# A change to a kernel

A Trainium2 kernel in raw Bass. Each change is traced through the code before it is run; then its result is given, and at the end why.

## The inputs

From the reference program:

~~~python
kernel_name = 'mk_seq_postln_d1_jaxref_r4_96a1fb'
_drawn_inputs = setup_inputs
def setup_inputs(seed: int=0):
    np.random.seed(seed)
    _w = jnp.asarray
    def _L0_attn_setup():
        import jax, jax.numpy as jnp
        import numpy as np
        B, T, D, H = (4, 512, 256, 16)
        HD = D // H
        NEG = -np.finfo(np.float32).max
        key = jax.random.key(seed)
        ks = jax.random.split(key, 9)
        s = 1.0 / np.sqrt(D)
        return {'x': jax.random.normal(ks[0], (B, T, D), jnp.float32), 'wq': jax.random.normal(ks[1], (D, D), jnp.float32) * s, 'bq': jax.random.normal(ks[2], (D,), jnp.float32) * 0.02, 'wk': jax.random.normal(ks[3], (D, D), jnp.float32) * s, 'bk': jax.random.normal(ks[4], (D,), jnp.float32) * 0.02, 'wv': jax.random.normal(ks[5], (D, D), jnp.float32) * s, 'bv': jax.random.normal(ks[6], (D,), jnp.float32) * 0.02, 'wo': jax.random.normal(ks[7], (D, D), jnp.float32) * s, 'bo': jax.random.normal(ks[8], (D,), jnp.float32) * 0.02}
    _L0_attn_in = _L0_attn_setup()
    def _L0_ffn_setup():
        import jax, jax.numpy as jnp
        import numpy as np
        D_MODEL = 256
        D_FF = 1024
        NUM_EXPERTS = 8
        B, N = (16, 256)
        key = jax.random.key(seed)
        ks = jax.random.split(key, 7)
        s_in = 1.0 / np.sqrt(D_MODEL)
        s_ff = 1.0 / np.sqrt(D_FF)
        return {'x': jax.random.normal(ks[0], (B, N, D_MODEL), dtype=jnp.float32), 'Wr': jax.random.uniform(ks[1], (D_MODEL, NUM_EXPERTS), jnp.float32, -s_in, s_in), 'br': jax.random.uniform(ks[2], (NUM_EXPERTS,), jnp.float32, -s_in, s_in), 'W1': jax.random.uniform(ks[3], (NUM_EXPERTS, D_MODEL, D_FF), jnp.float32, -s_in, s_in), 'b1': jax.random.uniform(ks[4], (NUM_EXPERTS, D_FF), jnp.float32, -s_in, s_in), 'W2': jax.random.uniform(ks[5], (NUM_EXPERTS, D_FF, D_MODEL), jnp.float32, -s_ff, s_ff), 'b2': jax.random.uniform(ks[6], (NUM_EXPERTS, D_MODEL), jnp.float32, -s_ff, s_ff)}
    _L0_ffn_in = _L0_ffn_setup()
    _d = {'L0_attn_x': _L0_attn_in['x'], 'L0_attn_wq': _L0_attn_in['wq'], 'L0_attn_bq': _L0_attn_in['bq'], 'L0_attn_wk': _L0_attn_in['wk'], 'L0_attn_bk': _L0_attn_in['bk'], 'L0_attn_wv': _L0_attn_in['wv'], 'L0_attn_bv': _L0_attn_in['bv'], 'L0_attn_wo': _L0_attn_in['wo'], 'L0_attn_bo': _L0_attn_in['bo'], 'L0_ffn_Wr': _L0_ffn_in['Wr'], 'L0_ffn_br': _L0_ffn_in['br'], 'L0_ffn_W1': _L0_ffn_in['W1'], 'L0_ffn_b1': _L0_ffn_in['b1'], 'L0_ffn_W2': _L0_ffn_in['W2'], 'L0_ffn_b2': _L0_ffn_in['b2']}
    _x0 = _d['L0_attn_x']
    _d['L0_attn_x'] = jax.random.normal(jax.random.fold_in(jax.random.key(seed), 1), (4, 1024, 256), dtype=_x0.dtype)
    del _x0
    return _d
def setup_inputs(seed=0):
    import zlib
    import numpy as np
    out = dict(_drawn_inputs(seed))
    spreads = {}
    factors = {'L0_attn_bq': 8.0,
     'L0_attn_bk': 64.0,
     'L0_attn_bo': 2.962,
     'L0_ffn_b1': 4.001,
     'L0_ffn_b2': 3.171,
     'L0_attn_bv': 2.737}
    for name, (base, spread) in spreads.items():
        noise = np.random.default_rng([zlib.crc32(name.encode()), seed]).standard_normal(out[name].shape)
        drawn = base * np.exp(spread * noise) if base else spread * noise
        out[name] = jnp.asarray(drawn.astype(out[name].dtype))
    for name, factor in factors.items():
        out[name] = (out[name] * factor).astype(out[name].dtype)
    return out
~~~

## The kernel

This version passes the check below. Parts that the changes do not touch are left out, as marked.

~~~python
from contextlib import ExitStack
import concourse.bass as bass
from concourse import mybir
F32 = mybir.dt.float32
F32R = mybir.dt.float32r
BF16 = mybir.dt.bfloat16
U32 = mybir.dt.uint32
ALU = mybir.AluOpType
ACT = mybir.ActivationFunctionType
AX_X = mybir.AxisListType.X
P = 128
HD = 16
G = 4
BANK = 512
PARTS = 3
EPS = 1e-5
MASKED = -3.0e38
DMA_DONE = 16
ROWS3 = 3 * HD
ROWS2 = ROWS3 + 2 * HD
ROWS = ROWS2 + HD
ROWS_MAX = ROWS + PARTS
EXP_UNITS = [
    [(0, 0, 4, 0)], [(0, 4, 4, 0)], [(1, 4, 4, 0)], [(2, 4, 4, 0)], [(3, 4, 4, 0)], [(4, 4, 4, 0)],
    [(1, 1, 3, 0), (7, 7, 1, 3)], [(3, 3, 1, 0), (5, 5, 3, 1)], [(2, 2, 2, 0), (6, 6, 2, 2)],
]
MAX_UNITS = [
    [(4, 0, 4, 0)], [(5, 0, 4, 0)], [(6, 0, 4, 0)], [(7, 0, 4, 0)], [(3, 0, 4, 0)], [(7, 4, 4, 0)],
    [(2, 0, 3, 0), (4, 4, 1, 3)], [(0, 0, 1, 0), (6, 4, 3, 1)], [(1, 0, 2, 0), (5, 4, 2, 2)],
]
UNITS = len(EXP_UNITS)
PARTIAL_OF_BLOCK, TAKES, PARTIALS = [], [[] for _ in MAX_UNITS], 0
# ... lines 33 to 35 left out
        for i, k0, count, at in segments:
# ... lines 37 to 40 left out
SLOTS = UNITS * G
MAX_SLOTS = 31
NEAR = 60
class Signal:
    def __init__(self, sem, by=1):
        self.sem, self.by, self.count = sem, by, 0
    def mark(self, at):
        self.count += self.by
        return (self, self.count, at)
class Queue:
    def __init__(self, price, latency):
        self.ops, self.waited, self.clock, self.price, self.latency = [], {}, 0.0, price, latency
    def wait(self, *tokens):
        for token in tokens:
            if token is None:
                continue
            signal, value, at = token
            self.clock = max(self.clock, at)
            if self.waited.get(signal, 0) < value:
                self.waited[signal] = value
                self.ops.append((None, signal.sem, value, None, None))
    def do(self, method, *args, signal=None, ns=None, **kw):
        self.ops.append((method, args, kw, signal and signal.sem, signal and signal.by))
        self.clock += self.price(args, kw) if ns is None else ns
        return signal.mark(self.clock + self.latency) if signal else None
    def play(self, engine):
        for method, a, b, sem, by in self.ops:
            if method is None:
                engine.wait_ge(a, b)
            else:
                made = method(*a, **b)
                if sem is not None:
                    made.then_inc(sem, by)
def columns(args, kw):
    found = [a for a in (*args[:2], kw.get("out"), kw.get("in_"), kw.get("in0")) if isinstance(a, bass.AP)]
    return max(a.free_size() for a in found)
def pe_price(args, kw):
    moving = args[2]
    passes = 4 if moving.dtype == F32 and args[0].free_size() > P else 1
    return passes * (moving.free_size() / 2.4 + 3)
def act_price(args, kw):
    return 60 + columns(args, kw) / 1.2 + (93 if "bias" in kw else 0)
def dve_price(args, kw):
    return 66 + columns(args, kw) / 0.96
def pool_price(args, kw):
    return 90 + columns(args, kw) * (1.2 if "pattern" in kw else 2.2)
def dma_price(args, kw):
    return 620
def post_ln_layer(nc, x, xT, wq, wk, wv, bqkT, bv, wo, bo, wr, br, w1, b1T, w2, b2, out):
    B, T, D = x.shape
    E, _, F = w1.shape
    C = T // P
    M = D // P
    FC = F // P
    H = D // HD
    GROUPS = H // G
    PAIRS = GROUPS // 2
    HALVES = T // BANK
    CH = BANK // P
    LAST = B * GROUPS
    P_RING = 8
    STAGE_RING = 2
    LN_RING = 2
    CHUNKS = M * F // BANK
    QT = BANK // 2
    SCALE = 1.0 / float(HD) ** 0.5
    with ExitStack() as ctx:
        def sb(name, shape, dt=F32):
            return ctx.enter_context(nc.sbuf_tensor(name, shape, dt))
        def ps(name, cols=BANK):
            return ctx.enter_context(nc.psum_tensor(name, [P, cols], F32))
        def sig(name, by=1):
            return Signal(ctx.enter_context(nc.semaphore(name)), by)
# ... lines 114 to 119 left out
        bqk_sb = sb("bqk_sb", [P, 2, M])
# ... lines 121 to 126 left out
        stack_q = [sb(f"stack_q{i}", [P, G, T], BF16) for i in range(3)]
        stack_k = [sb(f"stack_k{i}", [P, G, T], BF16) for i in range(3)]
# ... lines 129 to 133 left out
        prob = [sb(f"prob{i}", [P, BANK]) for i in range(P_RING)]
# ... lines 135 to 146 left out
        stage = [sb(f"stage{i}", [P, BANK]) for i in range(STAGE_RING)]
        w1_hi, w1_lo = (sb(n, [P, M, F], F32R) for n in ("w1_hi", "w1_lo"))
        w2_hi, w2_lo = (sb(n, [P, FC, D], F32R) for n in ("w2_hi", "w2_lo"))
        hidden_hi, hidden_lo = (sb(n, [P, FC, QT], F32R) for n in ("hidden_hi", "hidden_lo"))
        ln_in = [sb(f"ln_in{i}", [P, 2, D]) for i in range(LN_RING)]
        ln_stats = [sb(f"ln_stats{i}", [P, 2, 6]) for i in range(LN_RING)]
        ln_mv = [sb(f"ln_mv{i}", [P, 2, 2]) for i in range(LN_RING)]
        ln_var = [sb(f"ln_var{i}", [P, 2]) for i in range(LN_RING)]
        ln_rstd = [sb(f"ln_rstd{i}", [P, 2]) for i in range(LN_RING)]
        minus_half = sb("minus_half", [P, 2])
        max_ps = [ps(f"max_ps{i}") for i in range(2)]
        exp_ps = [ps(f"exp_ps{i}") for i in range(2)]
        dense_ps = [ps(f"dense_ps{i}") for i in range(2)]
        o_ps = ps("o_ps", T)
        s_const = sig("s_const")
        s_ones = sig("s_ones")
        s_load = sig("s_load", DMA_DONE)
        s_xT = sig("s_xT", DMA_DONE)
        s_x = sig("s_x", DMA_DONE)
        s_bias = sig("s_bias", DMA_DONE)
        s_stage = [sig(f"s_stage{i}", DMA_DONE) for i in range(STAGE_RING)]
        s_fill = [[sig(f"s_fill{i}_{c}", DMA_DONE) for c in range(G)] for i in range(3)]
        s_maxrow = [sig(f"s_maxrow{i}", DMA_DONE) for i in range(3)]
        s_sums, s_inv = sig("s_sums", DMA_DONE), sig("s_inv", DMA_DONE)
        s_out = [sig(f"s_out{i}", DMA_DONE) for i in range(LN_RING)]
        pe_max, pe_exp, pe_pv, pe_dense = sig("pe_max"), sig("pe_exp"), sig("pe_pv"), sig("pe_dense")
        dve_max, dve_row, dve_dense = sig("dve_max"), sig("dve_row"), sig("dve_dense")
        act_exp, act_o, act_dense = sig("act_exp"), sig("act_o"), sig("act_dense")
        pool_mask, pool_dense = sig("pool_mask"), sig("pool_dense")
        pe, act, dve = Queue(pe_price, 230), Queue(act_price, 70), Queue(dve_price, 70)
        pool, sp = Queue(pool_price, 100), Queue(dma_price, 1900)
        TE, VE, SE, GE, DMA = nc.tensor, nc.vector, nc.scalar, nc.gpsimd, nc.sync
        one = pool.do(GE.memset, identity[:, :], 0.0, signal=s_const)
        pool.do(GE.memset, causal[:, :], 0.0, signal=s_const)
        pool.do(GE.memset, inv_rows[:, :], 0.0, signal=s_const)
        pool.do(GE.memset, minus_half[:, :], -0.5, signal=s_const)
        zeroed = pool.do(GE.memset, v_ones[:, :, :, :], 1.0, signal=s_const)
        pool.wait(zeroed)
        t = pool.do(GE.affine_select, out=identity[:, :], in_=identity[:, :], compare_op=ALU.not_equal,
                    fill=1.0, base=0, pattern=[[-1, P]], channel_multiplier=1, signal=s_const)
        pool.do(GE.affine_select, out=causal[:, BANK - P:], in_=causal[:, BANK - P:], compare_op=ALU.is_ge,
                fill=MASKED, base=0, pattern=[[-1, P]], channel_multiplier=1, signal=s_const)
        constants = pool.do(GE.memset, ones[:, :], 1.0, signal=s_const)
        for i in range(3):
            ones_rows = dve.do(VE.memset, stack_k[i][ROWS:ROWS_MAX, :, :], 1.0, signal=s_ones)
        def load(dst, src):
            return sp.do(DMA.dma_start, dst, src, signal=s_load)
        def load_xT(b):
            sp.wait(xT_read[0])
            return sp.do(DMA.dma_start, xT_sb[:, :, :], xT[b].rearrange("(m p) t -> p m t", p=P), signal=s_xT)
        xT_read = [None]
        xT_loaded = [None] * B
        xT_loaded[0] = load_xT(0)
        for dst, src in ((wq_sb, wq), (wk_sb, wk)):
            load(dst[:, :, :], src.rearrange("(m p) n -> p m n", p=P))
        qk_weights = load(bqk_sb[:, :, :], bqkT)
        load(wv_sb[:, :, :], wv.rearrange("(m p) n -> p m n", p=P))
        load(bv_sb[:, :], bv.partition_broadcast(P))
        load(wo_sb[:, :, :], wo.rearrange("(m p) n -> p m n", p=P))
        load(bo_sb[:, :], bo.partition_broadcast(P))
        load(wr_sb[:, :, :], wr.rearrange("(m p) n -> p m n", p=P))
        weights = load(br_sb[:, :], br)
        qk_weights = weights
        bank_read = [None, None]
        bank_open = [False, False]
        banks_taken = [0]
        def bank_ready():
            return not bank_open[banks_taken[0] % 2]
        def take_bank():
            n = banks_taken[0] % 2
            banks_taken[0] += 1
            assert not bank_open[n]
            pe.wait(bank_read[n])
            bank_open[n] = True
            return n, dense_ps[n]
        def bank_was_read(n, token):
            bank_read[n], bank_open[n] = token, False
        deferred, serials = [], iter(range(1 << 20))
        def when(token, work, *args):
            deferred.append((token[2], next(serials), work, args))
        def run_deferred(until):
            ran = False
            while deferred and min(deferred)[0] <= until:
                first = min(deferred)
                deferred.remove(first)
                first[2](*first[3])
                ran = True
            return ran
        rest_read = [None]
        parts_done = {}
        fill_done = {}
        def qk_unit(p, which, half):
            b, m = p // PAIRS, p % PAIRS
            w_sb = (wq_sb, wk_sb)[which]
            pe.wait(qk_weights, xT_loaded[b])
            n, bank = take_bank()
            for j in range(M):
# ... lines 244 to 249 left out
            when(done, split_parts, p, which, half, n, bank, done)
        def split_parts(p, which, half, n, bank, done):
            bias = bqk_sb[:, which, p % PAIRS:p % PAIRS + 1]
            part = [parts[:, which, i, half * BANK:(half + 1) * BANK] for i in range(PARTS)]
            if p > 0:
                act.wait(*fill_done[2 * p - 2], *fill_done[2 * p - 1])
                dve.wait(*fill_done[2 * p - 2], *fill_done[2 * p - 1])
                pool.wait(*fill_done[2 * p - 2], *fill_done[2 * p - 1])
            act.wait(done)
            first = act.do(SE.activation, part[0], bank[:, :], ACT.Identity, bias=bias, scale=1.0, signal=act_dense)
            dve.wait(done, first, rest_read[0])
# ... lines 261 to 263 left out
            dve.wait(rest)
            second = dve.do(VE.tensor_copy, part[1], part_rest[:, :], signal=dve_dense)
            pool.wait(second)
            third = pool.do(GE.tensor_tensor, part[2], part_rest[:, :], part[1], ALU.subtract, signal=pool_dense)
            rest_read[0] = third
            parts_done.setdefault(p, []).append(third)
        exp_read = {}
        def fill(g, c):
            slot, p = g % 3, g // 2
            lane = (g % 2) * G + c
            src = parts[lane * HD:(lane + 1) * HD, :, :, :]
            sp.wait(parts_done[p][-1], exp_read.get(g - 3))
            q, k = stack_q[slot], stack_k[slot]
            for dst, a in (
                (k[0:ROWS3, c, :], src[:, 1, :, :]),
                (q[0:ROWS3, c, :], src[:, 0, 0:1, :].broadcast_to([HD, 3, T])),
                (k[ROWS3:ROWS2, c, :], src[:, 1, 0:2, :]),
                (q[ROWS3:ROWS2, c, :], src[:, 0, 1:2, :].broadcast_to([HD, 2, T])),
                (k[ROWS2:ROWS, c, :], src[:, 1, 0, :]),
                (q[ROWS2:ROWS, c, :], src[:, 0, 2, :]),
            ):
                done = sp.do(DMA.dma_start, dst, a, signal=s_fill[slot][c])
            fill_done.setdefault(g, []).append(done)
        v_done = {}
        def v_unit(b, t2):
            pe.wait(weights, xT_loaded[b])
            n, bank = take_bank()
            for i in range(2):
                for j in range(M):
                    tok = (2 * t2 + i) * P
                    done = pe.do(TE.matmul, bank[:, i * D:(i + 1) * D], xT_sb[:, j, tok:tok + P], wv_sb[:, j, :],
                                 start=(j == 0), stop=(j == M - 1), signal=pe_dense if i and j else None)
                if i == 0:
                    yield
            xT_read[0] = done
            when(done, v_store, b, t2, n, bank, done)
        def v_store(b, t2, n, bank, done):
            dve.wait(done, weights, constants, pv_done.get(b * GROUPS - 1))
            by_head = "p (r e c d) -> p r e c d"
            dims = dict(e=2, c=G, d=HD)
# ... lines 304 to 313 left out
        max_done, row_read, neg_sent, maxrow_done = [], [None], [None], {}
        def max_unit(g, n):
            c, u = n // UNITS, n % UNITS
            slot, bank = g % 3, max_ps[n % 2]
            pe.wait(fill_done[g][c])
            if g or n >= 2:
                pe.wait(max_done[g * SLOTS + n - 2])
            for s, (i, k0, count, at) in enumerate(MAX_UNITS[u]):
                final = s == len(MAX_UNITS[u]) - 1
                done = pe.do(TE.matmul, bank[:, at * P:(at + count) * P], stack_q[slot][0:ROWS, c, i * P:(i + 1) * P],
                             stack_k[slot][0:ROWS, c, k0 * P:(k0 + count) * P], start=True, stop=True,
                             signal=pe_max if final else None)
            when(done, take_max, g, n, bank, done)
# ... lines 327 to 339 left out
        def max_rows(g):
            dve.wait(max_done[-1], row_read[0])
            for i, (first, count) in enumerate(PARTIAL_OF_BLOCK):
                done = dve.do(VE.tensor_reduce, row_max[:, :, i], partial_max[:, :, first:first + count],
                              AX_X, ALU.max, signal=dve_row)
            turns_due.append((g, done))
        def max_turn(g, done):
            pe.wait(done, constants)
            n, bank = take_bank()
            done = pe.do(TE.transpose, bank[0:G * C, 0:P], row_max[:, :, :].rearrange("p c i -> p (c i)"),
                         identity[:, :], signal=pe_dense)
            row_read[0] = done
            when(done, negate, g, n, bank, done)
        def negate(g, n, bank, done):
# ... lines 354 to 362 left out
            dve.wait(t)
            t = dve.do(VE.tensor_tensor, neg_max[:, 2, :], neg_rest[:, :], neg_max[:, 1, :], ALU.subtract,
                       signal=dve_dense)
            sp.wait(t, exp_read.get(g - 3))
            for i in range(PARTS):
                t = sp.do(DMA.dma_start, stack_q[g % 3][ROWS + i:ROWS + i + 1, :, :].rearrange("p c t -> p (c t)"),
                          neg_max[:, i, :], signal=s_maxrow[g % 3])
            neg_sent[0] = maxrow_done[g] = t
        exp_done, prob_done, pv_done, pv_of_set = [], [], {}, []
        def exp_unit(g, n):
            u, c = n // G, n % G
            slot, serial = g % 3, g * SLOTS + n
            bank, p_sb = exp_ps[serial % 2], prob[serial % P_RING]
            pe.wait(maxrow_done[g], ones_rows)
            if serial >= 2:
                pe.wait(exp_done[serial - 2])
            for s, (j, q0, count, at) in enumerate(EXP_UNITS[u]):
                final = s == len(EXP_UNITS[u]) - 1
                done = pe.do(TE.matmul, bank[:, at * P:(at + count) * P],
                             stack_k[slot][0:ROWS_MAX, c, j * P:(j + 1) * P],
                             stack_q[slot][0:ROWS_MAX, c, q0 * P:(q0 + count) * P], start=True, stop=True,
                             signal=pe_exp if final else None)
            if n == SLOTS - 1:
                exp_read[g] = done
            when(done, exponential, g, n, bank, p_sb, done)
        def exponential(g, n, bank, p_sb, done):
            u, serial = n // G, g * SLOTS + n
            act.wait(done)
            if serial >= P_RING:
                act.wait(pv_of_set[(serial - P_RING) // G])
            t = act.do(SE.activation, p_sb[:, :], bank[:, :], ACT.Exp, scale=SCALE, signal=act_exp)
            exp_done.append(t)
            when(t, cut_future, u, serial, p_sb, t)
        def cut_future(u, serial, p_sb, t):
            for j, q0, count, at in EXP_UNITS[u]:
                if j == q0:
                    pool.wait(exp_done[serial])
                    block = p_sb[:, at * P:(at + 1) * P]
                    t = pool.do(GE.affine_select, out=block, in_=block, compare_op=ALU.is_ge, fill=0.0, base=0,
                                pattern=[[1, P]], channel_multiplier=-1, signal=pool_mask)
            prob_done.append(t)
# ... lines 404 to 426 left out
        def o_store(g):
            e = g % 2
            act.wait(pv_done[g], scaled_read[0])
            t = act.do(SE.copy, o_sb[:, :], o_ps[:, :], signal=act_o)
            o_read[0] = t
            o_stored[0] = g + 1
            first = HD * (1 - e)
            sp.wait(t)
            for c in range(G):
                row = 32 * c + first
                t = sp.do(DMA.dma_start, sums[32 * c:32 * c + 32, :], o_sb[row:row + 1, :], signal=s_sums)
            when(t, invert, g, t)
        def invert(g, t):
            dve.wait(t)
            t = dve.do(VE.reciprocal, sums[:, :], sums[:, :], signal=dve_dense)
            sp.wait(t, inv_rows_read[0], constants)
            for c in range(G):
                t = sp.do(DMA.dma_start, inv_rows[32 * c:32 * c + 1, :], sums[32 * c:32 * c + 32, :], signal=s_inv)
            when(t, spread, g, t)
        def spread(g, t):
# ... lines 447 to 450 left out
            for half in range(HALVES):
# ... lines 452 to 454 left out
                inv_rows_read[0] = t
                pool.wait(t)
                if e == 0 and r == 0:
                    pool.wait(attn_read[0])
                scaled = attn[:, r, cols] if e == 0 else o_sb[:, cols]
                t = pool.do(GE.tensor_tensor, scaled, o_sb[:, cols], inv_wide[:, :], ALU.mult, signal=pool_dense)
                inv_wide_read[0] = t
                if e == 1:
                    pool.wait(t)
                    t = pool.do(GE.tensor_tensor, attn[:, r, cols], attn[:, r, cols], scaled, ALU.add,
                                signal=pool_dense)
            scaled_read[0] = t
            attn_done[g] = t
        ln_turn, ln_open, ln_used = [0], [False] * LN_RING, [None] * LN_RING
        def layer_norm(bank, n, residual, outs, before, finish):
            k = ln_turn[0] % LN_RING
            ln_turn[0] += 1
            assert not ln_open[k]
            ln_open[k] = True
            y, stats, mv = ln_in[k], ln_stats[k], ln_mv[k]
            dve.wait(ln_used[k], *before)
            t = dve.do(VE.tensor_tensor, y[:, :, :], bank[:, :].rearrange("p (i d) -> p i d", i=2), residual,
                       ALU.add, signal=dve_dense)
# ... lines 478 to 485 left out
            t = dve.do(VE.tensor_scalar, ln_var[k][:, :], mv[:, :, 1], EPS, None, ALU.add, signal=dve_dense)
            pool.wait(t, constants)
            t = pool.do(GE.tensor_tensor, ln_rstd[k][:, :], ln_var[k][:, :], minus_half[:, :], ALU.pow,
                        signal=pool_dense)
            when(t, normalise, k, outs, t, finish)
        def normalise(k, outs, t, finish):
            dve.wait(t)
            y = ln_in[k]
            for i in range(2):
                t = dve.do(VE.tensor_scalar, outs[i] if outs else y[:, i, :], y[:, i, :], ln_mv[k][:, i, 0:1],
                           ln_rstd[k][:, i:i + 1], ALU.subtract, ALU.mult, signal=dve_dense)
            ln_used[k], ln_open[k] = t, False
            finish(t, k)
        x_ready, x1_used, x1_done = {}, {}, {}
        def load_x(b):
            sp.wait(x1_used.get((b - 1, 2 * HALVES - 1)))
            t = sp.do(DMA.dma_start, x1[:, :, :], x[b].rearrange("(c p) d -> p c d", p=P), signal=s_x)
            when(t, add_bo, b, t)
        def add_bo(b, t):
            pool.wait(t, weights)
            x_ready[b] = pool.do(GE.tensor_tensor, x1[:, :, :], x1[:, :, :],
                                 bo_sb[:, :].rearrange("p (o d) -> p o d", o=1).broadcast_to([P, C, D]),
                                 ALU.add, signal=pool_dense)
        def wo_unit(b, t2):
            pe.wait(weights, attn_done[(b + 1) * GROUPS - 1])
            n, bank = take_bank()
            for i in range(2):
                tok = (2 * t2 + i) * P
                for r in range(PAIRS):
                    done = pe.do(TE.matmul, bank[:, i * D:(i + 1) * D], attn[:, r, tok:tok + P], wo_sb[:, r, :],
                                 start=(r == 0), stop=(r == PAIRS - 1), signal=pe_dense if i and r else None)
                if i == 0:
                    yield
            attn_read[0] = done
            when(done, ln1, b, t2, n, bank, done)
        def ln1(b, t2, n, bank, done):
            rows = x1[:, 2 * t2:2 * t2 + 2, :]
            def finish(t, k):
                x1_done[(b, t2)] = t
                if t2 == C // 2 - 1:
                    when(t, add_up, b)
            layer_norm(bank, n, rows, [rows[:, 0, :], rows[:, 1, :]], [done, x_ready[b]], finish)
        sum_done, mean_done = {}, {}
        def add_up(b):
            dve.wait(x1_done[(b, C // 2 - 1)], mean_done.get(b - 1))
            sum_done[b] = dve.do(VE.tensor_reduce, x1_sum[:, :], x1[:, :, :].rearrange("p c d -> p d c"), AX_X,
                                 ALU.add, signal=dve_dense, ns=2200)
        def sum_unit(b):
            pe.wait(sum_done[b], constants)
            n, bank = take_bank()
            for m in range(M):
                done = pe.do(TE.matmul, bank[:, m:m + 1], x1_sum[:, m * P:(m + 1) * P], ones[:, :], start=True,
                             stop=True, signal=pe_dense if m == M - 1 else None, ns=430)
            when(done, store_sums, b, n, bank, done)
            yield
        def store_sums(b, n, bank, done):
            dve.wait(done)
            t = mean_done[b] = dve.do(VE.tensor_scalar, x1_mean[:, :], bank[:, 0:M], 1.0 / T, None, ALU.mult,
                                      signal=dve_dense)
            bank_was_read(n, t)
        def route_unit(b):
            pe.wait(mean_done[b], weights)
            n, bank = take_bank()
            for m in range(M):
                done = pe.do(TE.matmul, bank[0:1, 0:E], x1_mean[:, m:m + 1], wr_sb[:, m, :], start=(m == 0),
                             stop=(m == M - 1), signal=pe_dense if m == M - 1 else None, ns=100)
            when(done, pick, b, n, bank, done)
            yield
        def pick(b, n, bank, done):
            dve.wait(done, weights)
            t = dve.do(VE.tensor_tensor, route[:, :], bank[0:1, 0:E], br_sb[:, :], ALU.add, signal=dve_dense)
            bank_was_read(n, t)
            dve.wait(t)
            t = dve.do(VE.max, route_top[:, :], route[:, :], signal=dve_dense)
            dve.wait(t, bias_loaded.get(b - 1))
            t = dve.do(VE.max_index, route_at[:, :], route_top[:, :], route[:, :], signal=dve_dense)
            when(t, load_expert, b, t)
        stage_used, stage_turn = [()] * STAGE_RING, [0]
        w_used, bias_loaded, w_split, b2_added = [None], {}, {}, {}
        experts = {}
        def split(k, hi, lo, before):
            dve.wait(*before)
            t = dve.do(VE.tensor_copy, hi, stage[k][:, :], signal=dve_dense, ns=340)
            pool.wait(t, *before)
            u = pool.do(GE.tensor_tensor, lo, stage[k][:, :], hi.bitcast(F32), ALU.subtract, signal=pool_dense)
            stage_used[k] = (t, u)
            return u
        def load_expert(b, t):
            sp.wait(t, w_used[0], b2_added.get((b - 1, HALVES - 1)))
            def read_index(issue):
                experts[b] = nc.sync.value_load(route_at[0:1, 0:1], min_val=0, max_val=E - 1)
                return issue()
            sp.do(read_index, lambda: nc.sync.dma_start(
                b1_sb[:, :], b1T[bass.ds(experts[b], 1), :, :].rearrange("e p f -> p (e f)")), signal=s_bias)
            bias_loaded[b] = sp.do(lambda: nc.sync.dma_start(
                b2_sb[:, :], b2[bass.ds(experts[b], 1), :].broadcast_to([P, D])), signal=s_bias)
            for half in range(HALVES):
                when(bias_loaded[b], add_b2, b, half)
            for chunk in range(STAGE_RING):
                load_chunk(b, chunk)
        def load_chunk(b, chunk):
            k = stage_turn[0] % STAGE_RING
            stage_turn[0] += 1
            sp.wait(*stage_used[k])
            if chunk < CHUNKS:
                m, f0 = chunk // (F // BANK), chunk % (F // BANK) * BANK
                def issue():
                    return nc.sync.dma_start(stage[k][:, :], w1[bass.ds(experts[b], 1), m * P:(m + 1) * P,
                                                                f0:f0 + BANK].rearrange("e p f -> p (e f)"))
                hi, lo = (w[:, m, f0:f0 + BANK] for w in (w1_hi, w1_lo))
            else:
                f = (chunk - CHUNKS) * (BANK // D)
                def issue():
                    rows = w2[bass.ds(experts[b], 1), f * P:f * P + (BANK // D) * P, :]
                    return nc.sync.dma_start(stage[k][:, :].rearrange("p (f d) -> p f d", d=D),
                                             rows.rearrange("e (f p) d -> p (e f) d", p=P))
                hi, lo = (w[:, f:f + BANK // D, :].rearrange("p f d -> p (f d)") for w in (w2_hi, w2_lo))
            t = sp.do(issue, signal=s_stage[k])
            when(t, split_chunk, b, chunk, k, hi, lo, t)
        def split_chunk(b, chunk, k, hi, lo, t):
            done = split(k, hi, lo, [t, w_used[0]])
            w_split.setdefault(b, []).append(done)
            if chunk + STAGE_RING < 2 * CHUNKS:
                load_chunk(b, chunk + STAGE_RING)
        def add_b2(b, half):
            if (b, half) not in x1_turned:
                b2_waits.add((b, half))
                return
            pool.wait(bias_loaded[b], x1_turned[(b, half)], sum_done[b])
            rows = x1[:, half * CH:(half + 1) * CH, :]
            b2_added[(b, half)] = pool.do(GE.tensor_tensor, rows, rows,
                                          b2_sb[:, :].rearrange("p (o d) -> p o d", o=1).broadcast_to([P, CH, D]),
                                          ALU.add, signal=pool_dense)
        x1T_done, x1T_used, x1_turned, b2_waits = {}, [None], {}, set()
        def turn_unit(b, half, m):
            pe.wait(x1_done[(b, 2 * half)], x1_done[(b, 2 * half + 1)], constants)
            n, bank = take_bank()
            for i in range(CH):
                done = pe.do(TE.transpose, bank[:, i * P:(i + 1) * P],
                             x1[:, half * CH + i, m * P:(m + 1) * P], identity[:, :],
                             signal=pe_dense if i == CH - 1 else None, ns=109)
            if m == M - 1:
                x1_turned[(b, half)] = done
                if (b, half) in b2_waits:
                    when(done, add_b2, b, half)
            when(done, turn_store, b, half, m, n, bank, done)
            yield
        def turn_store(b, half, m, n, bank, done):
            hi, lo = x1T_hi[:, m, :], x1T_lo[:, m, :]
            act.wait(done, x1T_used[0])
            t = act.do(SE.copy, hi, bank[:, :], signal=act_dense)
            dve.wait(t)
            t = dve.do(VE.tensor_tensor, lo, bank[:, :], hi.bitcast(F32), ALU.subtract, signal=dve_dense)
            bank_was_read(n, t)
            x1T_done.setdefault((b, half), []).append(t)
        hidden_done, hidden_used = {}, [None]
        def ffn1_unit(b, q, f2):
            half = q // 2
            tok = slice((q % 2) * QT, (q % 2 + 1) * QT)
            pe.wait(w_split[b][-1], x1T_done[(b, half)][-1])
            n, bank = take_bank()
            for i in range(2):
                cols = slice((2 * f2 + i) * P, (2 * f2 + i + 1) * P)
                for m in range(M):
                    for w, a in ((w1_hi, x1T_hi), (w1_hi, x1T_lo), (w1_lo, x1T_hi)):
                        first, last = w is w1_hi and a is x1T_hi, w is w1_lo
                        done = pe.do(TE.matmul, bank[:, i * QT:(i + 1) * QT], w[:, m, cols], a[:, m, tok],
                                     start=(m == 0 and first), stop=(m == M - 1 and last),
                                     signal=pe_dense if i and m == M - 1 and last else None)
                if i == 0:
                    yield
            if q % 2 and f2 == FC // 2 - 1:
                x1T_used[0] = done
            when(done, relu, b, q, f2, n, bank, done)
            yield
        def relu(b, q, f2, n, bank, done):
            k = stage_turn[0] % STAGE_RING
            stage_turn[0] += 1
            act.wait(done, *stage_used[k])
            for i in range(2):
                cols = slice(i * QT, (i + 1) * QT)
                t = act.do(SE.activation, stage[k][:, cols], bank[:, cols], ACT.Relu,
                           bias=b1_sb[:, 2 * f2 + i:2 * f2 + i + 1], scale=1.0, signal=act_dense)
            bank_was_read(n, t)
            hi, lo = (h[:, 2 * f2:2 * f2 + 2, :].rearrange("p f t -> p (f t)") for h in (hidden_hi, hidden_lo))
            done = split(k, hi, lo, [t, hidden_used[0]])
            hidden_done.setdefault((b, q), []).append(done)
        def ffn2_unit(b, q):
            n, bank = take_bank()
            for i in range(2):
                tok = slice(i * P, (i + 1) * P)
                for f in range(FC):
                    pe.wait(hidden_done[(b, q)][f // 2])
                    for h, w in ((hidden_hi, w2_hi), (hidden_hi, w2_lo), (hidden_lo, w2_hi)):
                        first, last = w is w2_hi and h is hidden_hi, h is hidden_lo
                        end = f == FC - 1 and last
                        done = pe.do(TE.matmul, bank[:, i * D:(i + 1) * D], h[:, f, tok], w[:, f, :],
                                     start=(f == 0 and first), stop=end, signal=pe_dense if i and end else None)
                    if f % 2 and not (i and f == FC - 1):
                        yield
            hidden_used[0] = done
            if q == 2 * HALVES - 1:
                w_used[0] = done
            when(done, ln2, b, q, n, bank, done)
            yield
        def ln2(b, q, n, bank, done):
            def finish(t, k):
                rows = out[b].rearrange("(c p) d -> p c d", p=P)
                sp.wait(t)
                ln_used[k] = sp.do(DMA.dma_start, rows[:, 2 * q:2 * q + 2, :], ln_in[k][:, :, :], signal=s_out[k])
            layer_norm(bank, n, x1[:, 2 * q:2 * q + 2, :], None, [done, b2_added[(b, q // 2)]], finish)
            x1_used[(b, q)] = bank_read[n]
        def parts_ready(p):
            return len(parts_done.get(p, ())) == 2 * HALVES
        def prep_stream():
            for b in range(B):
                for r in range(PAIRS):
                    p = b * PAIRS + r
                    start = (2 * p - 3) * SLOTS + 6
                    if r == 1:
                        for t2 in range(C // 2):
                            yield (b * GROUPS * SLOTS + t2, lambda b=b: b == 0 or b * GROUPS - 1 in pv_done,
                                   v_unit(b, t2))
                    for i in range(2 * HALVES):
                        yield (start + 4 * i,
                               lambda b=b, p=p: xT_loaded[b] and (p == 0 or len(fill_done.get(2 * p - 1, ())) == G),
                               qk_unit(p, i % 2, i // 2))
        def post_stream():
            for b in range(B):
                at, span = ((b + 1) * GROUPS) * SLOTS + 8, GROUPS * SLOTS - 8
                units = [(lambda b=b: (b + 1) * GROUPS - 1 in attn_done and b in x_ready, wo_unit(b, t2), 1)
                         for t2 in range(C // 2)]
                units += [(lambda b=b: b in sum_done, sum_unit(b), .5), (lambda b=b: b in mean_done, route_unit(b), .2)]
                for q in range(2 * HALVES):
                    if q % 2 == 0:
                        units += [(lambda b=b, t=q + 1: (b, t) in x1_done, turn_unit(b, q // 2, m), .3)
                                  for m in range(M)]
                    units += [(lambda b=b, q=q: len(w_split.get(b, ())) == 2 * CHUNKS and
                               len(x1T_done.get((b, q // 2), ())) == M, ffn1_unit(b, q, f2), .8) for f2 in range(FC // 2)]
                    units += [(lambda b=b, q=q: len(hidden_done.get((b, q), ())) == FC // 2 and
                               (b, q // 2) in b2_added, ffn2_unit(b, q), 3.1)]
                total, done = sum(u[2] for u in units), 0
                for ready, unit, weight in units:
                    yield (at + span * done / total, ready, unit)
                    done += weight
        streams = [list(prep_stream()), list(post_stream())]
        exps = maxes = sets = 0
        dense_unit = None
        fills, next_x, next_xT = 0, 0, 1
        def started(*tokens):
            return max([pe.clock] + [t[2] for t in tokens if t])
        while True:
            run_deferred(pe.clock)
            if fills < LAST * G and sp.clock < pe.clock + 2000:
                g, c = fills // G, fills % G
                if parts_ready(g // 2) and (g < 3 or g - 3 in exp_read):
                    fill(g, c)
                    fills += 1
            if next_xT < B and not dense_unit and streams[0] and streams[0][0][0] >= (2 * next_xT * PAIRS - 3) * SLOTS:
                xT_loaded[next_xT] = load_xT(next_xT)
                next_xT += 1
            if next_x < B and (next_x == 0 or (next_x - 1, 2 * HALVES - 1) in x1_used):
                load_x(next_x)
                next_x += 1
            choices = []
            if exps < LAST * SLOTS:
                g = exps // SLOTS
                if g in maxrow_done and len(exp_done) > exps - 2 and (
                        exps < P_RING or len(pv_of_set) > (exps - P_RING) // G):
# ... lines 755 to 801 left out
        assert exps == maxes == LAST * SLOTS and sets == LAST * UNITS and not any(streams)
        sp.wait(*[(s, s.count, 0) for s in s_out])
        block = ctx.enter_context(nc.Block())
        @block.tensor
        def _(engine):
            pe.play(engine)
        @block.vector
        def _(engine):
            dve.play(engine)
        @block.scalar
        def _(engine):
            act.play(engine)
        @block.gpsimd
        def _(engine):
            pool.play(engine)
        @block.sync
        def _(engine):
            sp.play(engine)
def kernel(L0_attn_x, L0_attn_wq, L0_attn_bq, L0_attn_wk, L0_attn_bk, L0_attn_wv, L0_attn_bv, L0_attn_wo,
# ... lines 821 to 825 left out
    D = x.shape[-1]
    E = L0_ffn_W1.shape[0]
    wo = np.asarray(L0_attn_wo).reshape(D // P, 2, G, HD, D).transpose(0, 2, 1, 3, 4).reshape(D, D)
    bqkT = np.stack([np.asarray(L0_attn_bq).reshape(-1, P).T, np.asarray(L0_attn_bk).reshape(-1, P).T], axis=1)
# ... lines 830 to 839 left out
    for name, a in layouts.items():
        a = np.ascontiguousarray(a)
        arrays[f"in_{name}"] = a
        args.append(nc.dram_tensor(f"in_{name}", a.shape, mybir.dt.from_np(a.dtype), kind="ExternalInput").ap())
    out = nc.dram_tensor("out", x.shape, mybir.dt.from_np(x.dtype), kind="ExternalOutput").ap()
# ... lines 845 to 848 left out
~~~

## The check

Each version is built for the chip and then run in the instruction-level simulator with its race detector on. The run must end, and the outputs must be finite and agree with the reference within bounds. A version can fail by a data race, a semaphore race, a deadlock, NaN or inf, wrong values, a read of memory that it has not written, or a refusal by the build. The simulator fills memory that was never written with NaN and refuses most reads of bytes that still belong to an earlier tile.

## Change 1, to the kernel above

~~~diff
--- before.py
+++ after.py
@@ -19,7 +19,7 @@
 ROWS3 = 3 * HD
 ROWS2 = ROWS3 + 2 * HD
 ROWS = ROWS2 + HD
-ROWS_MAX = ROWS + PARTS
+STACK_ROWS_NS = 2500
 EXP_UNITS = [
     [(0, 0, 4, 0)], [(0, 4, 4, 0)], [(1, 4, 4, 0)], [(2, 4, 4, 0)], [(3, 4, 4, 0)], [(4, 4, 4, 0)],
     [(1, 1, 3, 0), (7, 7, 1, 3)], [(3, 3, 1, 0), (5, 5, 3, 1)], [(2, 2, 2, 0), (6, 6, 2, 2)],
@@ -159,12 +159,12 @@
         dense_ps = [ps(f"dense_ps{i}") for i in range(2)]
         o_ps = ps("o_ps", T)
         s_const = sig("s_const")
-        s_ones = sig("s_ones")
+        s_qk = sig("s_qk", DMA_DONE)
         s_load = sig("s_load", DMA_DONE)
         s_xT = sig("s_xT", DMA_DONE)
         s_x = sig("s_x", DMA_DONE)
         s_bias = sig("s_bias", DMA_DONE)
-        s_stage = [sig(f"s_stage{i}", DMA_DONE) for i in range(STAGE_RING)]
+        s_stage = [sig(f"s_stage{i}", DMA_DONE) for i in range(STAGE_RING + P_RING)]
         s_fill = [[sig(f"s_fill{i}_{c}", DMA_DONE) for c in range(G)] for i in range(3)]
         s_maxrow = [sig(f"s_maxrow{i}", DMA_DONE) for i in range(3)]
         s_sums, s_inv = sig("s_sums", DMA_DONE), sig("s_inv", DMA_DONE)
@@ -187,8 +187,11 @@
         pool.do(GE.affine_select, out=causal[:, BANK - P:], in_=causal[:, BANK - P:], compare_op=ALU.is_ge,
                 fill=MASKED, base=0, pattern=[[-1, P]], channel_multiplier=1, signal=s_const)
         constants = pool.do(GE.memset, ones[:, :], 1.0, signal=s_const)
-        for i in range(3):
-            ones_rows = dve.do(VE.memset, stack_k[i][ROWS:ROWS_MAX, :, :], 1.0, signal=s_ones)
+        def open_rows(i):
+            pool.do(GE.memset, stack_k[i][:, :, :], 1.0, signal=s_const, ns=STACK_ROWS_NS)
+            rows_open[i] = pool.do(GE.memset, stack_q[i][:, :, :], 0.0, signal=s_const, ns=STACK_ROWS_NS)
+        rows_open = [None] * 3
+        open_rows(0)
         def load(dst, src):
             return sp.do(DMA.dma_start, dst, src, signal=s_load)
         def load_xT(b):
@@ -198,15 +201,14 @@
         xT_loaded = [None] * B
         xT_loaded[0] = load_xT(0)
         for dst, src in ((wq_sb, wq), (wk_sb, wk)):
-            load(dst[:, :, :], src.rearrange("(m p) n -> p m n", p=P))
-        qk_weights = load(bqk_sb[:, :, :], bqkT)
+            sp.do(DMA.dma_start, dst[:, :, :], src.rearrange("(m p) n -> p m n", p=P), signal=s_qk)
+        qk_weights = sp.do(DMA.dma_start, bqk_sb[:, :, :], bqkT, signal=s_qk)
         load(wv_sb[:, :, :], wv.rearrange("(m p) n -> p m n", p=P))
         load(bv_sb[:, :], bv.partition_broadcast(P))
         load(wo_sb[:, :, :], wo.rearrange("(m p) n -> p m n", p=P))
         load(bo_sb[:, :], bo.partition_broadcast(P))
         load(wr_sb[:, :, :], wr.rearrange("(m p) n -> p m n", p=P))
         weights = load(br_sb[:, :], br)
-        qk_weights = weights
         bank_read = [None, None]
         bank_open = [False, False]
         banks_taken = [0]
@@ -272,7 +274,7 @@
             slot, p = g % 3, g // 2
             lane = (g % 2) * G + c
             src = parts[lane * HD:(lane + 1) * HD, :, :, :]
-            sp.wait(parts_done[p][-1], exp_read.get(g - 3))
+            sp.wait(*parts_done[p], exp_read.get(g - 3), rows_open[slot])
             q, k = stack_q[slot], stack_k[slot]
             for dst, a in (
                 (k[0:ROWS3, c, :], src[:, 1, :, :]),
@@ -373,14 +375,14 @@
             u, c = n // G, n % G
             slot, serial = g % 3, g * SLOTS + n
             bank, p_sb = exp_ps[serial % 2], prob[serial % P_RING]
-            pe.wait(maxrow_done[g], ones_rows)
+            pe.wait(maxrow_done[g])
             if serial >= 2:
                 pe.wait(exp_done[serial - 2])
             for s, (j, q0, count, at) in enumerate(EXP_UNITS[u]):
                 final = s == len(EXP_UNITS[u]) - 1
                 done = pe.do(TE.matmul, bank[:, at * P:(at + count) * P],
-                             stack_k[slot][0:ROWS_MAX, c, j * P:(j + 1) * P],
-                             stack_q[slot][0:ROWS_MAX, c, q0 * P:(q0 + count) * P], start=True, stop=True,
+                             stack_k[slot][:, c, j * P:(j + 1) * P],
+                             stack_q[slot][:, c, q0 * P:(q0 + count) * P], start=True, stop=True,
                              signal=pe_exp if final else None)
             if n == SLOTS - 1:
                 exp_read[g] = done
@@ -560,15 +562,37 @@
             dve.wait(t, bias_loaded.get(b - 1))
             t = dve.do(VE.max_index, route_at[:, :], route_top[:, :], route[:, :], signal=dve_dense)
             when(t, load_expert, b, t)
-        stage_used, stage_turn = [()] * STAGE_RING, [0]
+        staging = stage + prob
+        staging_used, staging_turn = [()] * len(staging), [0]
+        def take_staging(b):
+            n = staging_turn[0]
+            staging_turn[0] += 1
+            if b < B - 1:
+                return n % STAGE_RING
+            k = STAGE_RING + n % P_RING
+            if not staging_used[k]:
+                staging_used[k] = (pv_of_set[-1],)
+            return k
         w_used, bias_loaded, w_split, b2_added = [None], {}, {}, {}
         experts = {}
-        def split(k, hi, lo, before):
-            dve.wait(*before)
-            t = dve.do(VE.tensor_copy, hi, stage[k][:, :], signal=dve_dense, ns=340)
-            pool.wait(t, *before)
-            u = pool.do(GE.tensor_tensor, lo, stage[k][:, :], hi.bitcast(F32), ALU.subtract, signal=pool_dense)
-            stage_used[k] = (t, u)
+        def subtract(out, a, b, *before):
+            spare = 0 if maxes == LAST * SLOTS else 2500
+            ready = max(t[2] for t in before if t)
+            if max(dve.clock, ready) + spare < max(pool.clock, ready) + 600:
+                dve.wait(*before)
+                return dve.do(VE.tensor_tensor, out, a, b, ALU.subtract, signal=dve_dense)
+            pool.wait(*before)
+            return pool.do(GE.tensor_tensor, out, a, b, ALU.subtract, signal=pool_dense)
+        def split(k, hi, lo, *before):
+            src = staging[k][:, :]
+            if act.clock < dve.clock:
+                act.wait(*before)
+                t = act.do(SE.copy, hi, src, signal=act_dense)
+            else:
+                dve.wait(*before)
+                t = dve.do(VE.tensor_copy, hi, src, signal=dve_dense, ns=340)
+            u = subtract(lo, src, hi.bitcast(F32), t, *before)
+            staging_used[k] = (t, u)
             return u
         def load_expert(b, t):
             sp.wait(t, w_used[0], b2_added.get((b - 1, HALVES - 1)))
@@ -581,32 +605,33 @@
                 b2_sb[:, :], b2[bass.ds(experts[b], 1), :].broadcast_to([P, D])), signal=s_bias)
             for half in range(HALVES):
                 when(bias_loaded[b], add_b2, b, half)
-            for chunk in range(STAGE_RING):
+            for chunk in range(chunks_ahead(b)):
                 load_chunk(b, chunk)
+        def chunks_ahead(b):
+            return STAGE_RING if b < B - 1 else P_RING
         def load_chunk(b, chunk):
-            k = stage_turn[0] % STAGE_RING
-            stage_turn[0] += 1
-            sp.wait(*stage_used[k])
+            k = take_staging(b)
+            sp.wait(*staging_used[k])
             if chunk < CHUNKS:
                 m, f0 = chunk // (F // BANK), chunk % (F // BANK) * BANK
                 def issue():
-                    return nc.sync.dma_start(stage[k][:, :], w1[bass.ds(experts[b], 1), m * P:(m + 1) * P,
+                    return nc.sync.dma_start(staging[k][:, :], w1[bass.ds(experts[b], 1), m * P:(m + 1) * P,
                                                                 f0:f0 + BANK].rearrange("e p f -> p (e f)"))
                 hi, lo = (w[:, m, f0:f0 + BANK] for w in (w1_hi, w1_lo))
             else:
                 f = (chunk - CHUNKS) * (BANK // D)
                 def issue():
                     rows = w2[bass.ds(experts[b], 1), f * P:f * P + (BANK // D) * P, :]
-                    return nc.sync.dma_start(stage[k][:, :].rearrange("p (f d) -> p f d", d=D),
+                    return nc.sync.dma_start(staging[k][:, :].rearrange("p (f d) -> p f d", d=D),
                                              rows.rearrange("e (f p) d -> p (e f) d", p=P))
                 hi, lo = (w[:, f:f + BANK // D, :].rearrange("p f d -> p (f d)") for w in (w2_hi, w2_lo))
             t = sp.do(issue, signal=s_stage[k])
             when(t, split_chunk, b, chunk, k, hi, lo, t)
         def split_chunk(b, chunk, k, hi, lo, t):
-            done = split(k, hi, lo, [t, w_used[0]])
+            done = split(k, hi, lo, t, w_used[0])
             w_split.setdefault(b, []).append(done)
-            if chunk + STAGE_RING < 2 * CHUNKS:
-                load_chunk(b, chunk + STAGE_RING)
+            if chunk + chunks_ahead(b) < 2 * CHUNKS:
+                load_chunk(b, chunk + chunks_ahead(b))
         def add_b2(b, half):
             if (b, half) not in x1_turned:
                 b2_waits.add((b, half))
@@ -642,7 +667,7 @@
         def ffn1_unit(b, q, f2):
             half = q // 2
             tok = slice((q % 2) * QT, (q % 2 + 1) * QT)
-            pe.wait(w_split[b][-1], x1T_done[(b, half)][-1])
+            pe.wait(*w_split[b][:CHUNKS], *x1T_done[(b, half)])
             n, bank = take_bank()
             for i in range(2):
                 cols = slice((2 * f2 + i) * P, (2 * f2 + i + 1) * P)
@@ -659,18 +684,18 @@
             when(done, relu, b, q, f2, n, bank, done)
             yield
         def relu(b, q, f2, n, bank, done):
-            k = stage_turn[0] % STAGE_RING
-            stage_turn[0] += 1
-            act.wait(done, *stage_used[k])
+            k = take_staging(b)
+            act.wait(done, *staging_used[k])
             for i in range(2):
                 cols = slice(i * QT, (i + 1) * QT)
-                t = act.do(SE.activation, stage[k][:, cols], bank[:, cols], ACT.Relu,
+                t = act.do(SE.activation, staging[k][:, cols], bank[:, cols], ACT.Relu,
                            bias=b1_sb[:, 2 * f2 + i:2 * f2 + i + 1], scale=1.0, signal=act_dense)
             bank_was_read(n, t)
             hi, lo = (h[:, 2 * f2:2 * f2 + 2, :].rearrange("p f t -> p (f t)") for h in (hidden_hi, hidden_lo))
-            done = split(k, hi, lo, [t, hidden_used[0]])
+            done = split(k, hi, lo, t, hidden_used[0])
             hidden_done.setdefault((b, q), []).append(done)
         def ffn2_unit(b, q):
+            pe.wait(*w_split[b])
             n, bank = take_bank()
             for i in range(2):
                 tok = slice(i * P, (i + 1) * P)
@@ -720,14 +745,16 @@
                     if q % 2 == 0:
                         units += [(lambda b=b, t=q + 1: (b, t) in x1_done, turn_unit(b, q // 2, m), .3)
                                   for m in range(M)]
-                    units += [(lambda b=b, q=q: len(w_split.get(b, ())) == 2 * CHUNKS and
+                    units += [(lambda b=b, q=q: len(w_split.get(b, ())) >= CHUNKS and
                                len(x1T_done.get((b, q // 2), ())) == M, ffn1_unit(b, q, f2), .8) for f2 in range(FC // 2)]
-                    units += [(lambda b=b, q=q: len(hidden_done.get((b, q), ())) == FC // 2 and
+                    units += [(lambda b=b, q=q: len(hidden_done.get((b, q), ())) == FC // 2 and len(w_split[b]) == 2 * CHUNKS and
                                (b, q // 2) in b2_added, ffn2_unit(b, q), 3.1)]
                 total, done = sum(u[2] for u in units), 0
                 for ready, unit, weight in units:
                     yield (at + span * done / total, ready, unit)
                     done += weight
+        for i in (1, 2):
+            when((None, None, 9000.0 + 7000 * i), open_rows, i)
         streams = [list(prep_stream()), list(post_stream())]
         exps = maxes = sets = 0
         dense_unit = None
@@ -738,7 +765,7 @@
             run_deferred(pe.clock)
             if fills < LAST * G and sp.clock < pe.clock + 2000:
                 g, c = fills // G, fills % G
-                if parts_ready(g // 2) and (g < 3 or g - 3 in exp_read):
+                if parts_ready(g // 2) and rows_open[g % 3] and (g < 3 or g - 3 in exp_read):
                     fill(g, c)
                     fills += 1
             if next_xT < B and not dense_unit and streams[0] and streams[0][0][0] >= (2 * next_xT * PAIRS - 3) * SLOTS:
~~~

### Trace

1. The diff in order, without judgement.
   - `ROWS_MAX` (99) goes and `STACK_ROWS_NS` comes.
   - `s_ones` goes; `s_qk` comes; `s_stage` grows from 2 to 10 semaphores.
   - `open_rows(i)` on Pool replaces the DVE memset of ones rows in `stack_k`, and also zeroes `stack_q`.
   - The q/k weights and `bqk_sb` count on `s_qk`.
   - `fill` waits all of `parts_done[p]` and `rows_open[slot]`.
   - `exp_unit` drops `ones_rows` and contracts over all 128 rows.
   - `staging = stage + prob`; `take_staging(b)` chooses a buffer.
   - `split` may use ACT or DVE for `hi`, and `subtract` DVE or Pool for `lo`.
   - Chunk loading keeps 2 chunks ahead for b<3 and 8 for b=3.
   - `ffn1_unit` waits the first four splits; `ffn2_unit` waits all; the `ffn1` gate becomes `>= CHUNKS`.
   - `open_rows(1)` and `open_rows(2)` are deferred.

2. Do the 128 contracted rows all hold data? ROWS = 48+32+16 = 96. `fill` writes rows 0..95 and the three maximum DMAs write q rows 96..98. K rows 96..127 are 1.0 and q rows 99..127 are 0.0, so the extra product is 0. `fill` has `sp.wait(..., rows_open[slot])`, and the token is the second memset's cumulative count, so both memsets are covered. The maximum DMAs are issued later on SP, and PE waits `maxrow_done[g]`. The chain memset, SP wait, DMA, PE closes the removed `ones_rows` wait.

3. Does `s_qk` admit an ambiguous wait? It has three DMAs of 16 and only the total, 48, is waited. `s_load` has six DMAs and only 96 is waited. The Trainium skill's DMA page warns about waiting for part of a shared count; neither wait does that.

4. Can `open_rows(1)` come too late? It is deferred to 16000 and slot 2 to 23000, and the fill gate demands `rows_open[g % 3]`, so no fill is emitted without its token. The tuple `(None, None, 23000.0)` supplies `token[2]`, which is all `when` uses. Nothing writes those slots earlier.

5. Are the split's new engines covered? `subtract(lo, src, hi..., t, *before)` waits `t`, the load's or the relu's token, and `w_used` or `hidden_used` on whichever queue it takes. Since final tokens may now belong to DVE or Pool, `[-1]` would no longer suffice; `pe.wait(*w_split[b][:CHUNKS], ...)` and `pe.wait(*w_split[b])` name each one. ACT writing an F32R `hi` by copy has the same form as `turn_store`. `maxes` is a local assigned before the loop runs the deferred work.

6. Batch 3 uses buffers k = 2..9, which are `prob`. Could exponentials still own them? `load_expert(3)` follows `pick(3)`, the wo units and `attn_done[15]`, so every PV set has been issued. First use waits `pv_of_set[-1]`; by the Trainium skill's tensor engine page, matmuls complete in program order, so that covers earlier PV reads. Eight chunks take eight distinct buffers. The first four relus revisit chunks 0..3, already split. The fifth relu follows `ffn2_unit(3, 0)`, whose gate needs all eight splits. Batch 3 closes.

7. Batches 0..2 use `n % STAGE_RING`, two buffers. M=2, F=1024, so CHUNKS = 2*1024/512 = 4 and eight chunks are loaded. Suppose the batch's first turn n is even:
   - chunk 0 takes A, chunk 1 takes B;
   - split 0 sets `staging_used[A]` and loads chunk 2 into A; split 1 loads chunk 3 into B;
   - split 2 loads chunk 4 into A; split 3 loads chunk 5 into B.
   After split 3, `len(w_split[b])` is 4, while chunks 4 and 5 own A and B and have not been split.

8. May a relu be emitted now? The old gate was `== 2 * CHUNKS`; the new one is `>= CHUNKS` for every b. `ffn1_unit(b, 0, 0)` can therefore run, and `relu` calls `take_staging(b)`, n = 6, giving A. It does `act.wait(done, *staging_used[k])`, and `staging_used[A]` still holds the tokens of split 2. Nothing records chunk 4's DMA or its pending split. The activation writes A with no order against chunk 4's DMA write or split 4's reads.

9. Could split 4 run first and close this? Then `staging_used[A]` becomes split 4's tokens, but split 4 immediately calls `load_chunk(b, 6)`, which takes n = 6, buffer A. The relu then takes n = 7, buffer B, still owned by unsplit chunk 5. Two loads stay in flight over two buffers until split 6, so any relu before then lands on an owned buffer. `done` only covers the first four splits through the PE wait. No other wait closes it.

10. Is the relu really that early? In `post_stream` the weights from route to the first ffn1 are .2+.3+.3 = .8 of total 31.1, over a span of 136 slots: about 3.5 slots. The expert needs two bias DMAs and chunk DMAs priced 620 with 1900 latency, then split-gated reloads. Its fourth split is therefore probably later than the ffn1 slot, leaving the gate to decide. From split 2 to split 4 is one split (Pool subtraction 90+512*2.2 ≈ 1216 ns plus the 340 ns copy) and about 2.5 µs of DMA, over 4 µs; splits 6 and 7 need another such round. The first ffn1 is 12 matmuls of 256 columns, about 1.3 µs, after its PE wait. A relu before split 6 is expected. The loop that chooses dense units is left out, so the exact instant is not shown. Three batches, with up to four relus each before ffn2, give many chances.

11. Would it be a hang instead? Tokens refer only to instructions already emitted, so no cycle is formed. Space does not grow, since `prob` is reused.

12. The row padding, `s_qk`, engine choice and batch 3 ring close. The relaxed ffn1 gate for batches 0..2 does not: relu's ACT write into `stage` is unordered with a chunk DMA and with the later split's read. Wrong hidden values would follow, but the race detector should meet the unordered accesses first. A data race is forecast, with the unseen scheduler timing as the remaining doubt.

Verdict before the run: it fails with a data race (chance of passing: 13 in 100).

### Result

The version failed with a data race.

~~~text
RaceCondition: Single-core race (core 0)
WRITE(stage0) without proper synchronization with prior op WRITE(stage0) that updates s_stage0 to 48, but this WRITE only waited on s_stage0 >= 32. The prior op is SDMA packets on HWDGE queue of SP (qSPDynamicHW) engines 0,1,2,3,4,5,6,7,8,9,10,11,12,13,14,15 (#240 on engine 0).
Prior Instruction I-12310 :  SP DMACopy wait:S[pool_dense]>=36 out=[dt.float32@stage0_set:[[512, 128], [256, 2], [1, 256]], R64[SP_bcreg0_lo:SP_bcreg0_hi]] in=[dt.float32@in_w2_set:R[SP_tmp_12279][[256, 128], [32768, 2], [1, 256]], R64[SP_bcreg0_lo:SP_bcreg0_hi]] queue=qSPDynamicHW mode=Copy oob_is_err=True cce_op=AluOpType.bypass single_packet=False ant_dge_precooked=True  update:S[s_stage0]+=16
Current Instruction I-9263 : ACT Activation wait:S[pool_dense]>=36 out=[dt.float32@stage0_set:[[512, 128], [1, 256]]] in=[dt.float32@dense_ps1_set:[[512, 128], [1, 256]], dt.float32@b1_sb_set:[[8, 128], [1, 1]], 1, 0] func=ActivationFunctionType.Relu  update:S[act_dense]++1
~~~

## Trying a fix

Step 8 found this: `s_stage0` reaches 48 at the third load, chunk 4 from `in_w2`; I-9263 knows only 32. The full gate must return for batches with two buffers. `relu` also reads `b1_sb` without awaiting `bias_loaded[b]` itself.

~~~diff
--- before.py
+++ after.py
@@ -686,5 +686,5 @@
         def relu(b, q, f2, n, bank, done):
             k = take_staging(b)
-            act.wait(done, *staging_used[k])
+            act.wait(done, bias_loaded[b], *staging_used[k])
             for i in range(2):
                 cols = slice(i * QT, (i + 1) * QT)
@@ -746,5 +746,5 @@
                         units += [(lambda b=b, t=q + 1: (b, t) in x1_done, turn_unit(b, q // 2, m), .3)
                                   for m in range(M)]
-                    units += [(lambda b=b, q=q: len(w_split.get(b, ())) >= CHUNKS and
+                    units += [(lambda b=b, q=q: len(w_split.get(b, ())) >= (CHUNKS if b == B - 1 else 2 * CHUNKS) and
                                len(x1T_done.get((b, q // 2), ())) == M, ffn1_unit(b, q, f2), .8) for f2 in range(FC // 2)]
                     units += [(lambda b=b, q=q: len(hidden_done.get((b, q), ())) == FC // 2 and len(w_split[b]) == 2 * CHUNKS and
~~~

For batches 0 to 2 no relu takes a staging buffer until all eight chunks are split, so `staging_used` names the last readers. Batch 3 keeps the early gate over eight buffers. The bias wait is on DMAs issued before any chunk, so it adds no cycle. The remaining risk is a fault in the left-out scheduler lines or an ordering that moved work hid behind this race. Chance of passing: 83 in 100.

The patched version passed the check.

The pass confirms that both hunks together leave no fault the check finds; the patched version was not run on a chip. The gate hunk cures the fault. It gives up, in batches 0 to 2, the overlap of the first ffn1 with the last four chunks; batch 3 keeps it. Giving `relu` buffers of its own there would be another cure; that was not run. The `bias_loaded[b]` hunk was not run alone, so its need is not proven.

## Why change 1 failed

The rule comes from the code: a buffer handed to a load needs that load and its split waited before reuse, and `staging_used` records the split only once it is emitted. The original gate `== 2 * CHUNKS` protected this: after all eight splits `stage_used` named the last readers.

A chip can be harmed too: the Trainium skill's architecture page calls unsynchronized concurrent access a real hazard, and here either the hidden values or the `w2` chunk can be lost.

The trace in hindsight. The outcome and cause match. Steps 7 and 8 decided it. Step 10 rested on timing, on an assumed Pool subtraction and on the left-out dense-unit loop; the run settles that doubt, since a relu did come before chunk 4's load was covered. The race against split 4's reads, and those in batches 1 and 2, were not separately shown in a run. Step 9's other interleaving was not run. Its "any relu before then" is false beyond the first relu, because a relu takes a turn as well: after the relu at n = 7, the reload that follows split 5 takes n = 8, buffer A, over unsplit chunk 6, and the next relu takes B, which may then hold no load. That write of one load over another is a further fault that the trace missed, and no run showed it separately. Step 12 named wrong hidden values alone; where chunk 4's load lands before the relu's write, the `w2` chunk is lost instead. Step 6, on the last batch, was not reached by the check's verdict in the failing run; the patched version keeps that batch's ring and early gate and passed. Its gate excludes steps 8 and 9 for b < 3. The trace did not ask what orders the relu's read of `b1_sb`; no run showed a fault there.

To carry over. When a change lets another user of a shared staging ring start before all loads through the ring are split, count which buffers still hold loads that are not yet split, landed or not. Then check that the waits before the reuse, the ring's recorded tokens among them, cover those loads and the splits that read them, and not only the previous users.
